# A change to a kernel

A Trainium2 kernel in raw Bass. Each change is traced through the code before it is run; then its result is given, and at the end why.

## The inputs

From the reference program:

~~~python
kernel_name = 'mk_adaln_ffn_d1_seqx_r4_00b0e8'
_drawn_inputs = setup_inputs
def setup_inputs(seed: int=0):
    np.random.seed(seed)
    _w = jnp.asarray
    def _rec_inputs():
        import jax
        import jax.numpy as jnp
        _rk = jax.random.key(seed)
        x = -0.000125 + 0.9999 * jax.random.normal(jax.random.fold_in(_rk, 1), (32, 64, 1024), jnp.float32)
        _lenS = 64 - jax.random.randint(jax.random.fold_in(_rk, 7), (32,), 0, max(1, 64 // 4) + 1, jnp.int32)
        _lenS2 = 64 - jax.random.randint(jax.random.fold_in(_rk, 8), (32,), 0, max(1, 64 // 4) + 1, jnp.int32)
        cond_128 = 0.0061147 + 1.02565 * jax.random.normal(jax.random.fold_in(_rk, 11), (32, 128), jnp.float32)
        fside_S_0 = -0.022604 + 0.987366 * jax.random.normal(jax.random.fold_in(_rk, 12), (64,), jnp.float32)
        return (x, cond_128, fside_S_0)
    x, cond_128, fside_S_0 = _rec_inputs()
    def _L0_cond_setup():
        import jax, jax.numpy as jnp
        import numpy as np
        from jax import lax
        N, C_IN, L = (32, 64, 1024)
        C_OUT, K, GROUPS = (64, 9, 4)
        C_DIM, PAD, STRIDE = (128, 4, 1)
        key = jax.random.key(seed)
        k1, k2, k3, k4, k5 = jax.random.split(key, 5)
        x = jax.random.normal(k1, (N, C_IN, L), dtype=jnp.float32)
        c = jax.random.normal(k2, (N, C_DIM), dtype=jnp.float32)
        weight = jax.random.normal(k3, (C_OUT, C_IN // GROUPS, K), dtype=jnp.float32)
        c_weight = jax.random.normal(k4, (C_OUT, C_DIM), dtype=jnp.float32)
        bias = jax.random.normal(k5, (C_OUT,), dtype=jnp.float32)
        return {'x': x, 'c': c, 'weight': weight, 'c_weight': c_weight, 'bias': bias}
    _L0_cond_all = _L0_cond_setup()
    _L0_cond_in = {k: v for k, v in _L0_cond_all.items() if k in ('weight', 'c_weight')}
    del _L0_cond_all
    def _L0_ffn_setup():
        import jax, jax.numpy as jnp
        import numpy as np
        SCALE = 16.0 / 8.0
        key = jax.random.key(seed)
        ks = jax.random.split(key, 6)
        B, S, IN, OUT, E, R = (4, 512, 1024, 1024, 4, 8)
        x = jax.random.normal(ks[0], (B, S, IN), dtype=jnp.float32)
        W = jax.random.normal(ks[1], (OUT, IN), dtype=jnp.float32) * 0.02
        b = jax.random.normal(ks[2], (OUT,), dtype=jnp.float32) * 0.02
        A = jax.random.normal(ks[3], (E, R, IN), dtype=jnp.float32) * 0.02
        Bm = jax.random.normal(ks[4], (E, OUT, R), dtype=jnp.float32) * 0.02
        Wr = jax.random.normal(ks[5], (E, IN), dtype=jnp.float32) * 0.02
        return {'x': x, 'W': W, 'b': b, 'A': A, 'Bm': Bm, 'Wr': Wr}
    _L0_ffn_all = _L0_ffn_setup()
    _L0_ffn_in = {k: v for k, v in _L0_ffn_all.items() if k in ('W', 'b', 'A', 'Bm', 'Wr')}
    del _L0_ffn_all
    return {'x': x, 'cond_128': cond_128, 'fside_S_0': fside_S_0, 'L0_cond_weight': _L0_cond_in['weight'], 'L0_cond_c_weight': _L0_cond_in['c_weight'], 'L0_ffn_W': _L0_ffn_in['W'], 'L0_ffn_b': _L0_ffn_in['b'], 'L0_ffn_A': _L0_ffn_in['A'], 'L0_ffn_Bm': _L0_ffn_in['Bm'], 'L0_ffn_Wr': _L0_ffn_in['Wr']}
def setup_inputs(seed=0):
    import zlib
    import numpy as np
    out = dict(_drawn_inputs(seed))
    spreads = {}
    factors = {'L0_ffn_b': 30.598}
    for name, (base, spread) in spreads.items():
        noise = np.random.default_rng([zlib.crc32(name.encode()), seed]).standard_normal(out[name].shape)
        drawn = base * np.exp(spread * noise) if base else spread * noise
        out[name] = jnp.asarray(drawn.astype(out[name].dtype))
    for name, factor in factors.items():
        out[name] = (out[name] * factor).astype(out[name].dtype)
    return out
~~~

## The kernel

This version passes the check below.

~~~python
from contextlib import ExitStack
import concourse.bass as bass
from concourse import mybir
F32 = mybir.dt.float32
F32R = mybir.dt.float32r
ALU = mybir.AluOpType
ACT = mybir.ActivationFunctionType
AX_X = mybir.AxisListType.X
P = 128
BANK = 512
UNROLL = 2
LORA_SCALE = 2.0
def adaln_ffn(nc, x, cond, bias, conv_w, c_weight, W, b, A, Bm, Wr, out):
    N, C, L = x.shape
    C_OUT, CI, K = conv_w.shape
    COND = cond.shape[1]
    M = W.shape[0]
    EXPERTS, RANK = A.shape[0], A.shape[1]
    G = C // CI
    O = C_OUT // G
    R = L // P
    HALF = R // 2
    PAIR = P // C
    TILES = N // PAIR
    ER = EXPERTS * RANK
    HEAD = EXPERTS + ER
    COLS = HEAD + M
    MT = M // P
    SPLIT = 354
    BOUNDS = [0, SPLIT, 2 * SPLIT, COLS]
    NB = len(BOUNDS) - 1
    GN = PAIR * G
    RB = BANK // P
    assert C == C_OUT and K == 2 * HALF + 1 and R * CI == P and R * O == P and PAIR == 2
    assert G * P == BANK and R == 2 * RB and COLS - 2 * SPLIT <= BANK and TILES % UNROLL == 0
    LAST = TILES - UNROLL
    G_HI, G_HI2, G_LO, ONES = 0, ER, 2 * ER, 3 * ER
    x_rows = x.rearrange("n c l -> (n c) l")
    out_rows = out.rearrange("n c l -> (n c) l")
    with ExitStack() as ctx:
        def sb(name, shape, dt=F32):
            return ctx.enter_context(nc.sbuf_tensor(name, shape, dt))
        def sem(name):
            return ctx.enter_context(nc.semaphore(name))
        x_sb = sb("x_sb", [P, 2, L])
        y_sb = sb("y_sb", [P, 2, M])
        xt = sb("xt", [P, GN, R, CI])
        xp = sb("xp", [P, GN, P + 1])
        h32 = sb("h32", [P, R, P])
        h_hi = sb("h_hi", [P, 2, R, P], F32R)
        h_lo = sb("h_lo", [P, 2, R, P], F32R)
        w_hi = sb("w_hi", [P, R, COLS], F32R)
        w_lo = sb("w_lo", [P, R, COLS], F32R)
        w_nat = sb("w_nat", [P, MT, L])
        head_nat = sb("head_nat", [HEAD, L])
        toep = sb("toep", [P, 2, G, R, O])
        band = sb("band", [C_OUT, R, 2 * R, CI])
        conv_nat = sb("conv_nat", [C_OUT, CI * K])
        cond_nat = sb("cond_nat", [N, COND])
        cw_nat = sb("cw_nat", [C_OUT, COND])
        cond_t = sb("cond_t", [COND, N + C_OUT])
        bias_sb = sb("bias_sb", [N, C_OUT])
        shift = sb("shift", [N, C_OUT])
        shift_diag = sb("shift_diag", [N, N, C_OUT])
        shift_all = sb("shift_all", [P, N * C_OUT])
        ident = sb("ident", [P, P])
        ones = sb("ones", [N, P])
        bm_nat = sb("bm_nat", [P, MT, EXPERTS, RANK])
        b_nat = sb("b_nat", [P, MT])
        up_nat = sb("up_nat", [P, MT, P])
        up = sb("up", [P, M], F32R)
        gate = sb("gate", [P, 8])
        gates = sb("gates", [P, EXPERTS])
        mixed = sb("mixed", [P, ER])
        mix_parts = sb("mix_parts", [P, P])
        mix_t = sb("mix_t", [P, P], F32R)
        ps = ctx.enter_context(nc.psum_tensor("ps", [P, 8, BANK], F32))
        SETUP_BANKS = [NB, NB + 1, NB + 2]
        PREP = 2 * NB
        x_loaded = [sem(f"x_loaded{i}") for i in range(2)]
        x_copied = sem("x_copied")
        y_stored = [sem(f"y_stored{i}") for i in range(2)]
        w_loaded = [sem(f"w_loaded{i}") for i in range(MT)]
        conv_loaded = sem("conv_loaded")
        cond_loaded = sem("cond_loaded")
        head_loaded = sem("head_loaded")
        up_loaded = sem("up_loaded")
        ident_ready = sem("ident_ready")
        pool_step = sem("pool_step")
        band_ready = sem("band_ready")
        edges_ready = sem("edges_ready")
        fill_step = sem("fill_step")
        up_parts = sem("up_parts")
        setup_done = sem("setup_done")
        act_took = sem("act_took")
        dve_took = sem("dve_took")
        w_hi_ready = sem("w_hi_ready")
        diag_ready = sem("diag_ready")
        turned = sem("turned")
        xt_ready = sem("xt_ready")
        blocked = sem("blocked")
        xp_ready = sem("xp_ready")
        conv_done = sem("conv_done")
        h_ready = sem("h_ready")
        h_hi_ready = sem("h_hi_ready")
        h_lo_ready = sem("h_lo_ready")
        head_done = sem("head_done")
        max_ready = sem("max_ready")
        exp_ready = sem("exp_ready")
        gate_step = sem("gate_step")
        mix_ready = sem("mix_ready")
        mix_turned = sem("mix_turned")
        mix_t_ready = sem("mix_t_ready")
        y_done = sem("y_done")
        y_ready = sem("y_ready")
        GATE_STEPS = 5
        SETUP = [("toep", 0), ("toep", 1), ("cond", 0), ("ctx", 0)]
        SETUP += [("shift", i) for i in range(N * C_OUT // BANK)]
        SETUP += [("head", 0)]
        SETUP += [("w", (mt, half)) for mt in range(MT) for half in range(2)]
        SETUP += [("up", 0), ("up", 1)]
        BY_ACT = ("toep", "cond", "shift", "up")
        def place(kind, index):
            return SETUP.index((kind, index))
        def setup_bank(k):
            return ps[:, SETUP_BANKS[k % 3], :]
        def taken(eng, k):
            mine = SETUP[k][0] in BY_ACT
            n = sum((kind in BY_ACT) == mine for kind, _ in SETUP[:k + 1])
            eng.wait_ge(act_took if mine else dve_took, n)
        def uses(t, buf, ago=0):
            return (t - buf - ago) * 8 + 16
        W_NEED = [0] + [-(-(BOUNDS[i + 1] - HEAD) // P) for i in range(NB)]
        def w_groups(i):
            return range(place("w", (W_NEED[i], 0)), place("w", (W_NEED[i + 1] - 1, 1)) + 1)
        block = ctx.enter_context(nc.Block())
        @block.sync
        def _(sp):
            def load_x(u, row):
                sp.dma_start(x_sb[:, u, :], x_rows[bass.ds(row, P), :]).then_inc(x_loaded[u], 16)
            sp.dma_start(conv_nat[:], conv_w.rearrange("o c k -> o (c k)")).then_inc(conv_loaded, 16)
            load_x(0, 0)
            for mt in range(MT):
                sp.dma_start(w_nat[:, mt, :], W[mt * P:(mt + 1) * P, :]).then_inc(w_loaded[mt], 16)
            load_x(1, P)
            def store(buf, row):
                sp.dma_start(out_rows[bass.ds(row, P), :], y_sb[:, buf, :]).then_inc(y_stored[buf], 16)
            def slot(t, u):
                sp.wait_ge(x_copied, t + 1)
                load_x(u, (t + 2) * P)
                sp.wait_ge(y_ready, t + 1)
                store(u, t * P)
            with sp.Fori(0, LAST // UNROLL) as pair:
                for u in range(UNROLL):
                    slot(pair * UNROLL + u, u)
            for u in range(UNROLL):
                sp.wait_ge(y_ready, LAST + u + 1)
                store(u, (LAST + u) * P)
            for buf in range(2):
                sp.wait_ge(y_stored[buf], 16 * TILES // 2)
        @block.gpsimd
        def _(pool):
            nc.gpsimd.memset(ident[:], 0.0).then_inc(pool_step, 1)
            pool.wait_ge(pool_step, 1)
            nc.gpsimd.affine_select(out=ident[:], in_=ident[:], compare_op=ALU.not_equal, fill=1.0,
                                    base=0, pattern=[[-1, P]], channel_multiplier=1).then_inc(ident_ready, 1)
            nc.gpsimd.memset(band[:], 0.0).then_inc(pool_step, 1)
            pool.wait_ge(pool_step, 2)
            pool.wait_ge(conv_loaded, 16)
            for r in range(R):
                last = nc.gpsimd.tensor_copy(band[:, r, r:r + K, :],
                                             conv_nat[:].rearrange("p (c k) -> p k c", k=K))
                last.then_inc(band_ready, 1)
        @block.tensor
        def _(pe):
            def turn(out_ap, in_ap):
                n = in_ap.shape[0]
                return pe.transpose(out_ap, in_ap, ident[0:n, 0:n])
            def turn_x(u, half):
                bank = ps[:, PREP + half, :]
                src = x_sb[:, u, :].rearrange("p (j r) -> p r j", r=R)
                for i in range(RB):
                    last = turn(bank[:, i * P:(i + 1) * P], src[:, half * RB + i, :])
                last.then_inc(turned, 1)
            def block_x(s):
                for g in range(G):
                    last = turn(ps[:, PREP + s, g * P:(g + 1) * P],
                                xt[:, s * G + g, :, :].rearrange("p r c -> p (r c)"))
                last.then_inc(blocked, 1)
            def convolve(s):
                for g in range(G):
                    for i in range(2):
                        last = pe.matmul(ps[:, PREP + s, g * P:(g + 1) * P], xp[:, s * G + g, i:i + P],
                                         toep[:, i, g, :, :].rearrange("p r o -> p (r o)"),
                                         start=(i == 0), stop=(i == 1))
                last.then_inc(conv_done, 1)
            def product(buf, i, rs):
                a, z = BOUNDS[i], BOUNDS[i + 1]
                acc = ps[:, NB * buf + i, 0:z - a]
                for r in rs:
                    for lhs, rhs in ((h_hi, w_hi), (h_hi, w_lo), (h_lo, w_hi)):
                        last = pe.matmul(acc, lhs[:, buf, r, :], rhs[:, r, a:z],
                                         start=(r == 0 and lhs is h_hi and rhs is w_hi),
                                         stop=(r == R - 1 and lhs is h_lo))
                if rs[-1] == R - 1 and i == 0:
                    last.then_inc(head_done, 1)
            def lora_up(buf, t):
                pe.wait_ge(mix_t_ready, t + 1)
                for i in range(NB):
                    a = max(BOUNDS[i], HEAD)
                    z = BOUNDS[i + 1]
                    pe.matmul(ps[:, NB * buf + i, a - BOUNDS[i]:z - BOUNDS[i]], mix_t[:], up[:, a - HEAD:z - HEAD],
                              start=False, stop=True, skip_group_check=True).then_inc(y_done, 1)
            def setup(k):
                kind, index = SETUP[k]
                bank = setup_bank(k)
                if k >= 3:
                    taken(pe, k - 3)
                if kind == "toep":
                    pe.wait_ge(band_ready, R)
                    for r in range(R):
                        src = band[:, r, index * R:(index + 1) * R, :].rearrange("p l c -> p (l c)")
                        last = turn(bank[:, r * C_OUT:(r + 1) * C_OUT], src)
                elif kind == "cond":
                    pe.wait_ge(cond_loaded, 48)
                    turn(bank[:, 0:N], cond_nat[:])
                    last = turn(bank[:, N:N + C_OUT], cw_nat[:])
                elif kind == "ctx":
                    taken(pe, place("cond", 0))
                    last = pe.matmul(bank[0:N, 0:C_OUT], cond_t[:, 0:N], cond_t[:, N:N + C_OUT],
                                     start=True, stop=True)
                elif kind == "shift":
                    if index == 0:
                        pe.wait_ge(diag_ready, 1)
                        pe.wait_ge(edges_ready, 3)
                    n = BANK // C_OUT
                    last = pe.matmul(bank, ones[:], shift_diag[:, index * n:(index + 1) * n, :]
                                     .rearrange("p n o -> p (n o)"), start=True, stop=True)
                elif kind == "head":
                    pe.wait_ge(head_loaded, 32)
                    src = head_nat[:].rearrange("p (j r) -> p r j", r=R)
                    for r in range(R):
                        last = turn(bank[:, r * HEAD:(r + 1) * HEAD], src[:, r, :])
                elif kind == "w":
                    mt, half = index
                    if half == 0:
                        pe.wait_ge(w_loaded[mt], 16)
                    src = w_nat[:, mt, :].rearrange("p (j r) -> p r j", r=R)
                    for i in range(RB):
                        last = turn(bank[:, i * P:(i + 1) * P], src[:, half * RB + i, :])
                elif kind == "up":
                    if index == 0:
                        pe.wait_ge(up_parts, 5)
                    for i in range(MT // 2):
                        last = turn(bank[:, i * P:(i + 1) * P], up_nat[:, index * MT // 2 + i, :])
                last.then_inc(setup_done, 1)
            pe.wait_ge(ident_ready, 1)
            pe.wait_ge(x_loaded[0], 16)
            turn_x(0, 0)
            turn_x(0, 1)
            setup(place("toep", 0))
            setup(place("toep", 1))
            setup(place("cond", 0))
            pe.wait_ge(xt_ready, 2)
            block_x(0)
            block_x(1)
            setup(place("ctx", 0))
            taken(pe, place("toep", 1))
            pe.wait_ge(edges_ready, 2)
            for s in range(2):
                pe.wait_ge(xp_ready, s + 1)
                convolve(s)
            for k in range(place("shift", 0), place("w", (0, 0))):
                setup(k)
            def tile(t, u, first=False, last=False):
                buf, nxt = u, 1 - u
                for i in range(NB):
                    for rs in ((0, 1), (2, 3), (4, 5), (6, 7)):
                        step = (i, rs[0])
                        if first and rs[0] == 0:
                            for k in w_groups(i):
                                setup(k)
                            taken(pe, w_groups(i)[-1])
                        if step == (0, 0):
                            pe.wait_ge(h_lo_ready, t + 1)
                        product(buf, i, rs)
                        if first and step == (2, 4):
                            setup(place("up", 0))
                            setup(place("up", 1))
                        if step == (2, 4):
                            pe.wait_ge(h_ready, 2 * t + 2)
                            pe.wait_ge(mix_ready, t + 1)
                            if not last:
                                pe.wait_ge(h_ready, 2 * t + 4)
                            turn(ps[:, PREP, 0:P], mix_parts[:]).then_inc(mix_turned, 1)
                        if last:
                            continue
                        if step == (0, 0):
                            pe.wait_ge(x_loaded[nxt], uses(t + 1, nxt))
                            if not first:
                                pe.wait_ge(mix_t_ready, t)
                            turn_x(nxt, 0)
                        if step == (0, 2):
                            pe.wait_ge(h_ready, 2 * t + 2)
                            turn_x(nxt, 1)
                        if step == (0, 6):
                            pe.wait_ge(xt_ready, 2 * t + 4)
                            block_x(0)
                            block_x(1)
                        if step == (1, 2):
                            pe.wait_ge(xp_ready, 2 * t + 3)
                            convolve(0)
                        if step == (1, 6):
                            pe.wait_ge(xp_ready, 2 * t + 4)
                            convolve(1)
                if first:
                    taken(pe, place("up", 1))
                lora_up(buf, t)
            tile(0, 0, first=True)
            tile(1, 1)
            with pe.Fori(1, LAST // UNROLL) as pair:
                for u in range(UNROLL):
                    tile(pair * UNROLL + u, u)
            for u in range(UNROLL):
                tile(LAST + u, u, last=(u == UNROLL - 1))
        @block.scalar
        def _(act):
            act.dma_start(cond_nat[:], cond).then_inc(cond_loaded, 16)
            act.dma_start(cw_nat[:], c_weight).then_inc(cond_loaded, 16)
            act.dma_start(bias_sb[:], bias.rearrange("(a o) -> a o", a=1).broadcast_to([N, C_OUT])).then_inc(cond_loaded, 16)
            act.dma_start(head_nat[0:EXPERTS, :], Wr).then_inc(head_loaded, 16)
            act.dma_start(head_nat[EXPERTS:HEAD, :], A.rearrange("e r l -> (e r) l")).then_inc(head_loaded, 16)
            for e in range(EXPERTS):
                act.dma_start(bm_nat[:, :, e, :], Bm[e].rearrange("(m p) r -> p m r", p=P)).then_inc(up_loaded, 16)
            act.dma_start(b_nat[:], b.rearrange("(m p) -> p m", p=P), allow_slow_non_contiguous=True).then_inc(up_loaded, 16)
            def take_blocks(s, n):
                act.wait_ge(blocked, n)
                src = ps[:, PREP + s, :].rearrange("p (g j) -> p g j", g=G)
                nc.scalar.copy(xp[0:P // 2, s * G:(s + 1) * G, 1:P + 1], src[0:P // 2])
                nc.scalar.copy(xp[P // 2:P, s * G:(s + 1) * G, 0:P], src[P // 2:P]).then_inc(xp_ready, 1)
            def copy_x(t, u):
                act.wait_ge(x_loaded[u], uses(t, u))
                if not isinstance(t, int) or t >= 2:
                    act.wait_ge(y_stored[u], uses(t, u, 2))
                nc.scalar.copy(y_sb[:, u, :], x_sb[:, u, :]).then_inc(x_copied, 1)
            def round_h(buf, t):
                act.wait_ge(h_ready, 2 * t + 2)
                nc.scalar.copy(h_hi[:, buf, :, :], h32[:]).then_inc(h_hi_ready, 1)
            def setup(k):
                kind, index = SETUP[k]
                bank = setup_bank(k)
                act.wait_ge(setup_done, k + 1)
                if kind == "toep":
                    nc.scalar.copy(toep[:, index, :, :, :].rearrange("p g r o -> p r g o"),
                                   bank.rearrange("p (r g o) -> p r g o", r=R, g=G)).then_inc(act_took, 1)
                elif kind == "cond":
                    nc.scalar.copy(cond_t[:], bank[:, 0:N + C_OUT]).then_inc(act_took, 1)
                elif kind == "shift":
                    nc.scalar.copy(shift_all[:, index * BANK:(index + 1) * BANK], bank).then_inc(act_took, 1)
                elif kind == "head":
                    nc.scalar.copy(w_hi[:, :, 0:HEAD],
                                   bank[:, 0:R * HEAD].rearrange("p (r c) -> p r c", r=R)).then_inc(w_hi_ready, 1)
                elif kind == "w":
                    mt, half = index
                    a = HEAD + mt * P
                    nc.scalar.copy(w_hi[:, half * RB:(half + 1) * RB, a:a + P],
                                   bank.rearrange("p (r c) -> p r c", r=RB)).then_inc(w_hi_ready, 1)
                elif kind == "up":
                    nc.scalar.copy(up[:, index * BANK:(index + 1) * BANK], bank).then_inc(act_took, 1)
            setup(place("toep", 0))
            setup(place("toep", 1))
            setup(place("cond", 0))
            take_blocks(0, 1)
            take_blocks(1, 2)
            copy_x(0, 0)
            for k in range(place("shift", 0), place("w", (0, 0))):
                setup(k)
            round_h(0, 0)
            for k in w_groups(0):
                setup(k)
            def tile(t, u, first=False, last=False):
                buf = u
                if not last:
                    take_blocks(0, 2 * t + 3)
                    take_blocks(1, 2 * t + 4)
                if first:
                    for k in w_groups(1):
                        setup(k)
                act.wait_ge(max_ready, t + 1)
                nc.scalar.activation(gate[:, 4:4 + EXPERTS], ps[:, NB * buf, 0:EXPERTS], ACT.Exp,
                                     bias=gate[:, 0:1], accum_out=gate[:, 1:2]).then_inc(exp_ready, 1)
                if not last:
                    round_h(1 - buf, t + 1)
                    copy_x(t + 1, 1 - buf)
                if first:
                    for k in w_groups(2):
                        setup(k)
                    setup(place("up", 0))
                    setup(place("up", 1))
                act.wait_ge(mix_turned, t + 1)
                nc.scalar.copy(mix_t[:], ps[:, PREP, 0:P]).then_inc(mix_t_ready, 1)
            tile(0, 0, first=True)
            tile(1, 1)
            with act.Fori(1, LAST // UNROLL) as pair:
                for u in range(UNROLL):
                    tile(pair * UNROLL + u, u)
            for u in range(UNROLL):
                tile(LAST + u, u, last=(u == UNROLL - 1))
        @block.vector
        def _(dve):
            def take_x(half, n):
                dve.wait_ge(turned, n)
                slot = (half * RB + HALF) % R
                nc.vector.tensor_copy(xt[:, :, slot:slot + RB, :].rearrange("p n r c -> p r n c"),
                                      ps[:, PREP + half, :].rearrange("p (r n c) -> p r n c", r=RB, n=GN)
                                      ).then_inc(xt_ready, 1)
            def take_conv(s, n, t):
                dve.wait_ge(conv_done, n)
                if isinstance(t, int):
                    add = shift_all[:, (t * PAIR + s) * C_OUT:(t * PAIR + s + 1) * C_OUT]
                else:
                    add = shift_all[:, bass.ds(t * (PAIR * C_OUT) + s * C_OUT, C_OUT)]
                add = add.rearrange("p (r g o) -> p r g o", r=1, g=G).broadcast_to([P, R, G, O])
                nc.vector.tensor_tensor(h32[:, :, s * C_OUT:(s + 1) * C_OUT].rearrange("p r (g o) -> p r g o", g=G),
                                        ps[:, PREP + s, :].rearrange("p (g r o) -> p r g o", g=G, r=R),
                                        add, ALU.add).then_inc(h_ready, 1)
            def split_h(buf, t):
                dve.wait_ge(h_hi_ready, t + 1)
                nc.vector.tensor_tensor(h_lo[:, buf, :, :], h32[:], h_hi[:, buf, :, :].bitcast(F32),
                                        ALU.subtract).then_inc(h_lo_ready, 1)
            def setup(k):
                kind, index = SETUP[k]
                bank = setup_bank(k)
                if kind == "ctx":
                    dve.wait_ge(setup_done, k + 1)
                    nc.vector.tensor_tensor(shift[:], bank[0:N, 0:C_OUT], bias_sb[:], ALU.add).then_inc(dve_took, 1)
                    dve.wait_ge(dve_took, 1)
                    dve.wait_ge(ident_ready, 1)
                    nc.vector.tensor_tensor(
                        shift_diag[:],
                        shift[:].rearrange("p (n o) -> p n o", n=1).broadcast_to([N, N, C_OUT]),
                        ident[0:N, 0:N].rearrange("p (n o) -> p n o", o=1).broadcast_to([N, N, C_OUT]),
                        ALU.mult).then_inc(diag_ready, 1)
                elif kind == "head":
                    dve.wait_ge(w_hi_ready, 1)
                    nc.vector.tensor_tensor(w_lo[:, :, 0:HEAD], bank[:, 0:R * HEAD].rearrange("p (r c) -> p r c", r=R),
                                            w_hi[:, :, 0:HEAD].bitcast(F32), ALU.subtract).then_inc(dve_took, 1)
                elif kind == "w":
                    mt, half = index
                    a = HEAD + mt * P
                    dve.wait_ge(w_hi_ready, 2 + 2 * mt + half)
                    rs = slice(half * RB, (half + 1) * RB)
                    nc.vector.tensor_tensor(w_lo[:, rs, a:a + P], bank.rearrange("p (r c) -> p r c", r=RB),
                                            w_hi[:, rs, a:a + P].bitcast(F32), ALU.subtract).then_inc(dve_took, 1)
            def up_columns():
                bm = bm_nat[:].rearrange("p m e r -> p m (e r)")
                bb = b_nat[:].rearrange("p (m a) -> p m a", a=1)
                dve.wait_ge(up_loaded, 16 * (EXPERTS + 1))
                dve.wait_ge(fill_step, 3)
                nc.vector.tensor_copy(up_nat[:, :, G_HI:G_HI + ER].bitcast(F32R), bm).then_inc(up_parts, 1)
                nc.vector.tensor_copy(up_nat[:, :, G_LO:G_LO + ER].bitcast(F32R), bm).then_inc(up_parts, 1)
                nc.vector.tensor_copy(up_nat[:, :, ONES:ONES + 1].bitcast(F32R), bb).then_inc(up_parts, 1)
                dve.wait_ge(up_parts, 3)
                nc.vector.tensor_tensor(up_nat[:, :, G_HI2:G_HI2 + ER], bm, up_nat[:, :, G_HI:G_HI + ER],
                                        ALU.subtract).then_inc(up_parts, 1)
                nc.vector.tensor_tensor(up_nat[:, :, ONES + 1:ONES + 2], bb, up_nat[:, :, ONES:ONES + 1],
                                        ALU.subtract).then_inc(up_parts, 1)
            nc.vector.memset(xp[0:P // 2, :, 0:1], 0.0).then_inc(edges_ready, 1)
            nc.vector.memset(xp[P // 2:P, :, P:P + 1], 0.0).then_inc(edges_ready, 1)
            nc.vector.memset(ones[:], 1.0).then_inc(edges_ready, 1)
            nc.vector.memset(mix_parts[:, ONES:P], 0.0).then_inc(fill_step, 1)
            nc.vector.memset(up_nat[:, :, ONES:P], 0.0).then_inc(fill_step, 1)
            dve.wait_ge(fill_step, 1)
            nc.vector.memset(mix_parts[:, ONES:ONES + 2], 1.0).then_inc(fill_step, 1)
            take_x(0, 1)
            take_x(1, 2)
            setup(place("ctx", 0))
            dve.wait_ge(act_took, 3 + N * C_OUT // BANK)
            take_conv(0, 1, 0)
            take_conv(1, 2, 0)
            setup(place("head", 0))
            split_h(0, 0)
            for k in w_groups(0):
                setup(k)
            def gating(buf, t):
                logits = ps[:, NB * buf, 0:EXPERTS]
                down = ps[:, NB * buf, EXPERTS:HEAD].rearrange("p (e r) -> p e r", e=EXPERTS)
                base = t * GATE_STEPS
                dve.wait_ge(head_done, t + 1)
                nc.vector.tensor_reduce(gate[:, 0:1], logits, AX_X, ALU.max, negate=True).then_inc(max_ready, 1)
                dve.wait_ge(exp_ready, t + 1)
                nc.vector.reciprocal(gate[:, 2:3], gate[:, 1:2]).then_inc(gate_step, 1)
                dve.wait_ge(gate_step, base + 1)
                nc.vector.tensor_scalar(gates[:], gate[:, 4:4 + EXPERTS], gate[:, 2:3], LORA_SCALE,
                                        ALU.mult, ALU.mult).then_inc(gate_step, 1)
                dve.wait_ge(gate_step, base + 2)
                nc.vector.tensor_tensor(mixed[:].rearrange("p (e r) -> p e r", e=EXPERTS), down,
                                        gates[:].rearrange("p (e r) -> p e r", r=1)
                                        .broadcast_to([P, EXPERTS, RANK]), ALU.mult).then_inc(gate_step, 1)
                dve.wait_ge(gate_step, base + 3)
                nc.vector.tensor_copy(mix_parts[:, G_HI:G_HI + ER].bitcast(F32R), mixed[:]).then_inc(gate_step, 1)
                nc.vector.tensor_copy(mix_parts[:, G_HI2:G_HI2 + ER].bitcast(F32R), mixed[:]).then_inc(gate_step, 1)
                dve.wait_ge(gate_step, base + 5)
                nc.vector.tensor_tensor(mix_parts[:, G_LO:G_LO + ER], mixed[:], mix_parts[:, G_HI:G_HI + ER],
                                        ALU.subtract).then_inc(mix_ready, 1)
            def finish(t, u):
                buf = u
                dve.wait_ge(x_copied, t + 1)
                for i in range(NB):
                    a, z = max(BOUNDS[i], HEAD), BOUNDS[i + 1]
                    dve.wait_ge(y_done, NB * t + i + 1)
                    last = nc.vector.tensor_tensor(y_sb[:, buf, a - HEAD:z - HEAD],
                                                   ps[:, NB * buf + i, a - BOUNDS[i]:z - BOUNDS[i]],
                                                   y_sb[:, buf, a - HEAD:z - HEAD], ALU.add)
                last.then_inc(y_ready, 1)
            def tile(t, u, first=False, last=False):
                buf = u
                if not last:
                    take_x(0, 2 * t + 3)
                    take_x(1, 2 * t + 4)
                if first:
                    for k in w_groups(1):
                        setup(k)
                if not last:
                    take_conv(0, 2 * t + 3, t + 1)
                gating(buf, t)
                if not last:
                    take_conv(1, 2 * t + 4, t + 1)
                    split_h(1 - buf, t + 1)
                if first:
                    for k in w_groups(2):
                        setup(k)
                    up_columns()
                finish(t, u)
            tile(0, 0, first=True)
            tile(1, 1)
            with dve.Fori(1, LAST // UNROLL) as pair:
                for u in range(UNROLL):
                    tile(pair * UNROLL + u, u)
            for u in range(UNROLL):
                tile(LAST + u, u, last=(u == UNROLL - 1))
_INS = ['x', 'cond_128', 'fside_S_0', 'L0_cond_weight', 'L0_cond_c_weight', 'L0_ffn_W', 'L0_ffn_b',
        'L0_ffn_A', 'L0_ffn_Bm', 'L0_ffn_Wr']
_OUTS = [((32, 64, 1024), 'float32')]
def kernel(**inputs):
    import numpy as _np
    import concourse.bacc as _bacc
    from concourse import mybir as _mybir
    from concourse.bass_utils import run_bass_kernel_spmd as _run
    nc = _bacc.Bacc("TRN2", target_bir_lowering=False, num_devices=1)
    arrays, args = {}, []
    for name in _INS:
        a = _np.ascontiguousarray(inputs[name])
        arrays[f"in_{name}_dram"] = a
        args.append(nc.dram_tensor(f"in_{name}_dram", a.shape, _mybir.dt.from_np(a.dtype), kind="ExternalInput").ap())
    for i, (shape, dtype) in enumerate(_OUTS):
        dt = _mybir.dt.from_np(_np.dtype(dtype))
        args.append(nc.dram_tensor(f"out_{i}_dram", shape, dt, kind="ExternalOutput").ap())
    adaln_ffn(nc, *args)
    r = _run(nc, [arrays], core_ids=[0])
    got = tuple(r.results[0][f"out_{i}_dram"] for i in range(len(_OUTS)))
    return got[0]
~~~

## The check

Each version is built for the chip and then run in the instruction-level simulator with its race detector on. The run must end, and the outputs must be finite and agree with the reference within bounds. A version can fail by a data race, a semaphore race, a deadlock, NaN or inf, wrong values, a read of memory that it has not written, or a refusal by the build. The simulator fills memory that was never written with NaN and refuses most reads of bytes that still belong to an earlier tile. The race detector takes semaphore waits and drains, with what follows from them, as order. Queue order serves between TensorE's matmuls and transposes, except in the row-tile case below; on another engine it does not order a compute instruction's write after an earlier compute instruction's read, whatever the distance. It also counts as data races, when nothing orders them, two engines on one PSUM bank and 32-partition quadrant, reads included; two matmuls from different row tiles of one tiling mode into one bank and quadrant; and two Pool instructions in which different Q7 cores both read or both write the same 16 partitions, the cores being counted from each operand's start partition. A wait on an engine's compute instruction covers its earlier compute instructions. Most reads of SBUF or PSUM bytes last written under another tensor's name are refused, padding included.

## Change 1, to the kernel above

~~~diff
--- before.py
+++ after.py
@@ -44,7 +44,7 @@
             return ctx.enter_context(nc.semaphore(name))
         x_sb = sb("x_sb", [P, 2, L])
         y_sb = sb("y_sb", [P, 2, M])
-        xt = sb("xt", [P, GN, R, CI])
+        xr = sb("xr", [P, R, P + 1])
         xp = sb("xp", [P, GN, P + 1])
         h32 = sb("h32", [P, R, P])
         h_hi = sb("h_hi", [P, 2, R, P], F32R)
@@ -54,7 +54,7 @@
         w_nat = sb("w_nat", [P, MT, L])
         head_nat = sb("head_nat", [HEAD, L])
         toep = sb("toep", [P, 2, G, R, O])
-        band = sb("band", [C_OUT, R, 2 * R, CI])
+        band = sb("band", [C_OUT, R, 2, CI, R])
         conv_nat = sb("conv_nat", [C_OUT, CI * K])
         cond_nat = sb("cond_nat", [N, COND])
         cw_nat = sb("cw_nat", [C_OUT, COND])
@@ -96,10 +96,8 @@
         dve_took = sem("dve_took")
         w_hi_ready = sem("w_hi_ready")
         diag_ready = sem("diag_ready")
-        turned = sem("turned")
-        xt_ready = sem("xt_ready")
-        blocked = sem("blocked")
-        xp_ready = sem("xp_ready")
+        xr_ready = sem("xr_ready")
+        xp_loaded = sem("xp_loaded")
         conv_done = sem("conv_done")
         h_ready = sem("h_ready")
         h_hi_ready = sem("h_hi_ready")
@@ -134,20 +132,25 @@
         def w_groups(i):
             return range(place("w", (W_NEED[i], 0)), place("w", (W_NEED[i + 1] - 1, 1)) + 1)
         block = ctx.enter_context(nc.Block())
+        def move_x(eng):
+            for i in range(GN):
+                eng.dma_start(xp[:, i, :], xr[i * CI:(i + 1) * CI, :, :]).then_inc(xp_loaded, 16)
         @block.sync
         def _(sp):
             def load_x(u, row):
                 sp.dma_start(x_sb[:, u, :], x_rows[bass.ds(row, P), :]).then_inc(x_loaded[u], 16)
-            sp.dma_start(conv_nat[:], conv_w.rearrange("o c k -> o (c k)")).then_inc(conv_loaded, 16)
             load_x(0, 0)
             for mt in range(MT):
                 sp.dma_start(w_nat[:, mt, :], W[mt * P:(mt + 1) * P, :]).then_inc(w_loaded[mt], 16)
-            load_x(1, P)
+                if mt == 2:
+                    load_x(1, P)
             def store(buf, row):
                 sp.dma_start(out_rows[bass.ds(row, P), :], y_sb[:, buf, :]).then_inc(y_stored[buf], 16)
             def slot(t, u):
                 sp.wait_ge(x_copied, t + 1)
                 load_x(u, (t + 2) * P)
+                sp.wait_ge(xr_ready, t + 3)
+                move_x(sp)
                 sp.wait_ge(y_ready, t + 1)
                 store(u, t * P)
             with sp.Fori(0, LAST // UNROLL) as pair:
@@ -164,29 +167,11 @@
             pool.wait_ge(pool_step, 1)
             nc.gpsimd.affine_select(out=ident[:], in_=ident[:], compare_op=ALU.not_equal, fill=1.0,
                                     base=0, pattern=[[-1, P]], channel_multiplier=1).then_inc(ident_ready, 1)
-            nc.gpsimd.memset(band[:], 0.0).then_inc(pool_step, 1)
-            pool.wait_ge(pool_step, 2)
-            pool.wait_ge(conv_loaded, 16)
-            for r in range(R):
-                last = nc.gpsimd.tensor_copy(band[:, r, r:r + K, :],
-                                             conv_nat[:].rearrange("p (c k) -> p k c", k=K))
-                last.then_inc(band_ready, 1)
         @block.tensor
         def _(pe):
             def turn(out_ap, in_ap):
                 n = in_ap.shape[0]
                 return pe.transpose(out_ap, in_ap, ident[0:n, 0:n])
-            def turn_x(u, half):
-                bank = ps[:, PREP + half, :]
-                src = x_sb[:, u, :].rearrange("p (j r) -> p r j", r=R)
-                for i in range(RB):
-                    last = turn(bank[:, i * P:(i + 1) * P], src[:, half * RB + i, :])
-                last.then_inc(turned, 1)
-            def block_x(s):
-                for g in range(G):
-                    last = turn(ps[:, PREP + s, g * P:(g + 1) * P],
-                                xt[:, s * G + g, :, :].rearrange("p r c -> p (r c)"))
-                last.then_inc(blocked, 1)
             def convolve(s):
                 for g in range(G):
                     for i in range(2):
@@ -217,10 +202,10 @@
                 if k >= 3:
                     taken(pe, k - 3)
                 if kind == "toep":
-                    pe.wait_ge(band_ready, R)
+                    pe.wait_ge(band_ready, 2 * R)
                     for r in range(R):
-                        src = band[:, r, index * R:(index + 1) * R, :].rearrange("p l c -> p (l c)")
-                        last = turn(bank[:, r * C_OUT:(r + 1) * C_OUT], src)
+                        last = turn(bank[:, r * C_OUT:(r + 1) * C_OUT],
+                                    band[:, r, index, :, :].rearrange("p c l -> p (c l)"))
                 elif kind == "cond":
                     pe.wait_ge(cond_loaded, 48)
                     turn(bank[:, 0:N], cond_nat[:])
@@ -255,64 +240,40 @@
                         last = turn(bank[:, i * P:(i + 1) * P], up_nat[:, index * MT // 2 + i, :])
                 last.then_inc(setup_done, 1)
             pe.wait_ge(ident_ready, 1)
-            pe.wait_ge(x_loaded[0], 16)
-            turn_x(0, 0)
-            turn_x(0, 1)
-            setup(place("toep", 0))
-            setup(place("toep", 1))
-            setup(place("cond", 0))
-            pe.wait_ge(xt_ready, 2)
-            block_x(0)
-            block_x(1)
-            setup(place("ctx", 0))
-            taken(pe, place("toep", 1))
-            pe.wait_ge(edges_ready, 2)
-            for s in range(2):
-                pe.wait_ge(xp_ready, s + 1)
+            for k in range(place("w", (0, 0))):
+                setup(k)
+            pe.wait_ge(xp_loaded, 16 * GN)
+            for s in range(PAIR):
                 convolve(s)
-            for k in range(place("shift", 0), place("w", (0, 0))):
+            for k in w_groups(0):
                 setup(k)
             def tile(t, u, first=False, last=False):
-                buf, nxt = u, 1 - u
+                buf = u
                 for i in range(NB):
-                    for rs in ((0, 1), (2, 3), (4, 5), (6, 7)):
-                        step = (i, rs[0])
-                        if first and rs[0] == 0:
-                            for k in w_groups(i):
-                                setup(k)
-                            taken(pe, w_groups(i)[-1])
-                        if step == (0, 0):
-                            pe.wait_ge(h_lo_ready, t + 1)
-                        product(buf, i, rs)
-                        if first and step == (2, 4):
+                    ahead = list(w_groups(i + 1)) if first and i + 1 < NB else []
+                    if first:
+                        taken(pe, w_groups(i)[-1])
+                    if i == 0:
+                        pe.wait_ge(h_lo_ready, t + 1)
+                    for r in range(R):
+                        product(buf, i, (r,))
+                        if ahead:
+                            setup(ahead.pop(0))
+                        if first and (i, r) == (2, 3):
                             setup(place("up", 0))
                             setup(place("up", 1))
-                        if step == (2, 4):
-                            pe.wait_ge(h_ready, 2 * t + 2)
-                            pe.wait_ge(mix_ready, t + 1)
-                            if not last:
-                                pe.wait_ge(h_ready, 2 * t + 4)
-                            turn(ps[:, PREP, 0:P], mix_parts[:]).then_inc(mix_turned, 1)
-                        if last:
-                            continue
-                        if step == (0, 0):
-                            pe.wait_ge(x_loaded[nxt], uses(t + 1, nxt))
+                        if (i, r) == (1, 0) and not last:
+                            pe.wait_ge(xp_loaded, 16 * GN * (t + 2))
                             if not first:
                                 pe.wait_ge(mix_t_ready, t)
-                            turn_x(nxt, 0)
-                        if step == (0, 2):
-                            pe.wait_ge(h_ready, 2 * t + 2)
-                            turn_x(nxt, 1)
-                        if step == (0, 6):
-                            pe.wait_ge(xt_ready, 2 * t + 4)
-                            block_x(0)
-                            block_x(1)
-                        if step == (1, 2):
-                            pe.wait_ge(xp_ready, 2 * t + 3)
                             convolve(0)
-                        if step == (1, 6):
-                            pe.wait_ge(xp_ready, 2 * t + 4)
+                        if (i, r) == (1, 4) and not last:
                             convolve(1)
+                        if (i, r) == (2, 5):
+                            if not last:
+                                pe.wait_ge(h_ready, 2 * t + 3)
+                            pe.wait_ge(mix_ready, t + 1)
+                            turn(ps[:, PREP, 0:P], mix_parts[:]).then_inc(mix_turned, 1)
                 if first:
                     taken(pe, place("up", 1))
                 lora_up(buf, t)
@@ -325,21 +286,18 @@
                 tile(LAST + u, u, last=(u == UNROLL - 1))
         @block.scalar
         def _(act):
+            act.dma_start(conv_nat[:], conv_w.rearrange("o c k -> o (c k)")).then_inc(conv_loaded, 16)
             act.dma_start(cond_nat[:], cond).then_inc(cond_loaded, 16)
             act.dma_start(cw_nat[:], c_weight).then_inc(cond_loaded, 16)
             act.dma_start(bias_sb[:], bias.rearrange("(a o) -> a o", a=1).broadcast_to([N, C_OUT])).then_inc(cond_loaded, 16)
-            act.dma_start(head_nat[0:EXPERTS, :], Wr).then_inc(head_loaded, 16)
-            act.dma_start(head_nat[EXPERTS:HEAD, :], A.rearrange("e r l -> (e r) l")).then_inc(head_loaded, 16)
-            for e in range(EXPERTS):
-                act.dma_start(bm_nat[:, :, e, :], Bm[e].rearrange("(m p) r -> p m r", p=P)).then_inc(up_loaded, 16)
-            act.dma_start(b_nat[:], b.rearrange("(m p) -> p m", p=P), allow_slow_non_contiguous=True).then_inc(up_loaded, 16)
-            def take_blocks(s, n):
-                act.wait_ge(blocked, n)
-                src = ps[:, PREP + s, :].rearrange("p (g j) -> p g j", g=G)
-                nc.scalar.copy(xp[0:P // 2, s * G:(s + 1) * G, 1:P + 1], src[0:P // 2])
-                nc.scalar.copy(xp[P // 2:P, s * G:(s + 1) * G, 0:P], src[P // 2:P]).then_inc(xp_ready, 1)
+            def reorder_x(t, u):
+                act.wait_ge(x_loaded[u], uses(t, u))
+                if not isinstance(t, int) or t > 0:
+                    act.wait_ge(xp_loaded, 16 * GN * t)
+                src = x_sb[:, u, :].rearrange("p (b r) -> p r b", r=R)
+                nc.scalar.copy(xr[:, 0:HALF, 1:P + 1], src[:, HALF:R, :])
+                nc.scalar.copy(xr[:, HALF:R, 0:P], src[:, 0:HALF, :]).then_inc(xr_ready, 1)
             def copy_x(t, u):
-                act.wait_ge(x_loaded[u], uses(t, u))
                 if not isinstance(t, int) or t >= 2:
                     act.wait_ge(y_stored[u], uses(t, u, 2))
                 nc.scalar.copy(y_sb[:, u, :], x_sb[:, u, :]).then_inc(x_copied, 1)
@@ -367,22 +325,28 @@
                                    bank.rearrange("p (r c) -> p r c", r=RB)).then_inc(w_hi_ready, 1)
                 elif kind == "up":
                     nc.scalar.copy(up[:, index * BANK:(index + 1) * BANK], bank).then_inc(act_took, 1)
-            setup(place("toep", 0))
-            setup(place("toep", 1))
-            setup(place("cond", 0))
-            take_blocks(0, 1)
-            take_blocks(1, 2)
+            reorder_x(0, 0)
+            act.wait_ge(edges_ready, 2)
+            act.wait_ge(xr_ready, 1)
+            move_x(act)
+            act.dma_start(head_nat[0:EXPERTS, :], Wr).then_inc(head_loaded, 16)
+            act.dma_start(head_nat[EXPERTS:HEAD, :], A.rearrange("e r l -> (e r) l")).then_inc(head_loaded, 16)
+            for e in range(EXPERTS):
+                act.dma_start(bm_nat[:, :, e, :], Bm[e].rearrange("(m p) r -> p m r", p=P)).then_inc(up_loaded, 16)
+            act.dma_start(b_nat[:], b.rearrange("(m p) -> p m", p=P), allow_slow_non_contiguous=True).then_inc(up_loaded, 16)
+            for k in range(place("w", (0, 0))):
+                if SETUP[k][0] != "ctx":
+                    setup(k)
             copy_x(0, 0)
-            for k in range(place("shift", 0), place("w", (0, 0))):
-                setup(k)
             round_h(0, 0)
             for k in w_groups(0):
                 setup(k)
-            def tile(t, u, first=False, last=False):
+            reorder_x(1, 1)
+            act.wait_ge(conv_done, 2)
+            act.wait_ge(xr_ready, 2)
+            move_x(act)
+            def tile(t, u, first=False, last=False, ahead=True):
                 buf = u
-                if not last:
-                    take_blocks(0, 2 * t + 3)
-                    take_blocks(1, 2 * t + 4)
                 if first:
                     for k in w_groups(1):
                         setup(k)
@@ -392,6 +356,8 @@
                 if not last:
                     round_h(1 - buf, t + 1)
                     copy_x(t + 1, 1 - buf)
+                if ahead:
+                    reorder_x(t + 2, buf)
                 if first:
                     for k in w_groups(2):
                         setup(k)
@@ -405,15 +371,9 @@
                 for u in range(UNROLL):
                     tile(pair * UNROLL + u, u)
             for u in range(UNROLL):
-                tile(LAST + u, u, last=(u == UNROLL - 1))
+                tile(LAST + u, u, last=(u == UNROLL - 1), ahead=False)
         @block.vector
         def _(dve):
-            def take_x(half, n):
-                dve.wait_ge(turned, n)
-                slot = (half * RB + HALF) % R
-                nc.vector.tensor_copy(xt[:, :, slot:slot + RB, :].rearrange("p n r c -> p r n c"),
-                                      ps[:, PREP + half, :].rearrange("p (r n c) -> p r n c", r=RB, n=GN)
-                                      ).then_inc(xt_ready, 1)
             def take_conv(s, n, t):
                 dve.wait_ge(conv_done, n)
                 if isinstance(t, int):
@@ -456,7 +416,7 @@
                 bm = bm_nat[:].rearrange("p m e r -> p m (e r)")
                 bb = b_nat[:].rearrange("p (m a) -> p m a", a=1)
                 dve.wait_ge(up_loaded, 16 * (EXPERTS + 1))
-                dve.wait_ge(fill_step, 3)
+                dve.wait_ge(fill_step, 4)
                 nc.vector.tensor_copy(up_nat[:, :, G_HI:G_HI + ER].bitcast(F32R), bm).then_inc(up_parts, 1)
                 nc.vector.tensor_copy(up_nat[:, :, G_LO:G_LO + ER].bitcast(F32R), bm).then_inc(up_parts, 1)
                 nc.vector.tensor_copy(up_nat[:, :, ONES:ONES + 1].bitcast(F32R), bb).then_inc(up_parts, 1)
@@ -465,15 +425,19 @@
                                         ALU.subtract).then_inc(up_parts, 1)
                 nc.vector.tensor_tensor(up_nat[:, :, ONES + 1:ONES + 2], bb, up_nat[:, :, ONES:ONES + 1],
                                         ALU.subtract).then_inc(up_parts, 1)
-            nc.vector.memset(xp[0:P // 2, :, 0:1], 0.0).then_inc(edges_ready, 1)
-            nc.vector.memset(xp[P // 2:P, :, P:P + 1], 0.0).then_inc(edges_ready, 1)
+            nc.vector.memset(xr[:, 0:HALF, 0:1], 0.0).then_inc(edges_ready, 1)
+            nc.vector.memset(xr[:, HALF:R, P:P + 1], 0.0).then_inc(edges_ready, 1)
             nc.vector.memset(ones[:], 1.0).then_inc(edges_ready, 1)
             nc.vector.memset(mix_parts[:, ONES:P], 0.0).then_inc(fill_step, 1)
+            nc.vector.memset(band[:], 0.0).then_inc(fill_step, 1)
+            dve.wait_ge(fill_step, 2)
+            nc.vector.memset(mix_parts[:, ONES:ONES + 2], 1.0).then_inc(fill_step, 1)
+            taps = conv_nat[:].rearrange("p (c k) -> p c k", k=K)
+            dve.wait_ge(conv_loaded, 16)
+            for r in range(R):
+                nc.vector.tensor_copy(band[:, r, 0, :, r:R], taps[:, :, 0:R - r]).then_inc(band_ready, 1)
+                nc.vector.tensor_copy(band[:, r, 1, :, 0:r + 1], taps[:, :, R - r:K]).then_inc(band_ready, 1)
             nc.vector.memset(up_nat[:, :, ONES:P], 0.0).then_inc(fill_step, 1)
-            dve.wait_ge(fill_step, 1)
-            nc.vector.memset(mix_parts[:, ONES:ONES + 2], 1.0).then_inc(fill_step, 1)
-            take_x(0, 1)
-            take_x(1, 2)
             setup(place("ctx", 0))
             dve.wait_ge(act_took, 3 + N * C_OUT // BANK)
             take_conv(0, 1, 0)
@@ -515,9 +479,6 @@
                 last.then_inc(y_ready, 1)
             def tile(t, u, first=False, last=False):
                 buf = u
-                if not last:
-                    take_x(0, 2 * t + 3)
-                    take_x(1, 2 * t + 4)
                 if first:
                     for k in w_groups(1):
                         setup(k)
~~~

### Trace

1. Hunks in order.
- `xt` becomes `xr` [P, R, P+1] (4128 bytes per partition against 4096), and `band` becomes [C_OUT, R, 2, CI, R] at the same size.
- `turned`, `xt_ready`, `blocked` and `xp_ready` go. `xr_ready` and `xp_loaded` come.
- `move_x` adds eight SBUF-to-SBUF DMAs. SP loses the conv load, moves `load_x(1, P)` earlier, and `slot` calls `move_x(sp)`.
- Pool loses the band build.
- PE loses `turn_x` and `block_x`. "toep" reads the new band. The start-up runs setups 0 to 8, convolves, then runs `w_groups(0)`. `tile` prepares the next w group with one `setup` per r, and moves the convolutions.
- ACT gains the conv load and `reorder_x`, and issues the first two moves.
- DVE gains the band build, changes the `fill_step` counts, and loses `take_x`.

2. Numbers. R=8, HALF=4, G=4, CI=16, GN=8, TILES=16, HEAD=36, COLS=1060. SETUP indices: toep 0-1, cond 2, ctx 3, shift 4-7 (2048/512=4), head 8, w 9-24, up 25-26. W_NEED is [0, ceil(318/128)=3, ceil(672/128)=6, ceil(1024/128)=8]. So `w_groups(0)` is 9-14, `w_groups(1)` is 15-20 and `w_groups(2)` is 21-24.

3. Is the new band the same Toeplitz? For row r, window position l = r+k. Half 0 holds l=r..7 from `taps[:, :, 0:R - r]`. Half 1 holds l-8 = 0..r from `taps[:, :, R - r:K]`, which is r+1 taps. At r=0 that is 8 and 1, at r=7 it is 1 and 8. The transpose puts c*8+l on partitions. `move_x` walks 16 channels by 8 rows, also giving c*8+l. Slots 0-3 take residues 4-7 at columns 1:129 and slots 4-7 take residues 0-3 at columns 0:128, with zeros in the remaining columns. The values agree.

4. Are the DMA operands legal? `xp[:, i, :]` is [128,129] and `xr[i*CI:(i+1)*CI, :, :]` is [16,8,129], both 16512 elements. Each side takes partitions from dim 0 alone, so the Trainium skill's warning about later dims stepping partitions is not met. Whether the builder accepts unequal shapes with equal counts is not stated. This remains a small doubt.

5. Initialisation and fill counts. `fill_step`: the `mix_parts` memset and the band memset give 2, the wait is 2, the ones memset gives 3, and `up_nat` gives 4, matching `dve.wait_ge(fill_step, 4)`. `band_ready` gets 16, matching `2 * R`. The `xr` edges are covered by `act.wait_ge(edges_ready, 2)` before the first move. `conv_loaded` reaches 16 from the ACT load. These close.

6. Can xr be overwritten while a move reads it? `reorder_x(t + 2)` waits for `16 * GN * (t + 2)`, so moves 0..t+1 are complete. Move t+2 is issued after `xr_ready` t+3, so one batch is in flight and the full count is unambiguous. For xp, `reorder_x(t + 2)` follows `round_h(1 - buf, t + 1)`, which waits h_ready 2t+4, hence conv_done 2t+4. The early move of tile 1 has `act.wait_ge(conv_done, 2)`. This closes.

7. x_sb: `copy_x` lost its load wait, but the matching `reorder_x` on ACT waited earlier. `load_x` of t+2 waits x_copied t+1, and that increment follows `reorder_x(t)`. This closes.

8. Start-up on PE: k=4 waits `taken(pe, 1)`, so both toep halves are copied before convolving. k=6 needs ctx, and DVE runs it after the band build. k=8 needs shift 5. Then xp_loaded 128 comes from ACT's first move, issued before its setups. Convolution feeds `take_conv`, `round_h` and DVE's head setup. k=11 needs head taken, which DVE reaches after `take_conv(1, 2, 0)`. No cycle here.

9. Tile 0, i=0 on PE: `taken(pe, 14)`, h_lo_ready 1, then r=0..5 each run `setup(15..20)`, waiting on 12..17. ACT reaches `w_groups(1)` after `reorder_x(1, 1)` and its move, whose waits (x_loaded[1], xp_loaded 128, conv_done 2, xr_ready 2) are already satisfiable. DVE's `w_groups(1)` is first in its tile. So 15-20 proceed.

10. Tile 0, i=1 on PE: `ahead` is [21, 22, 23, 24].
- r=0: `setup(21)` needs 18 taken, then xp_loaded 256, then `convolve(0)`, giving conv_done 3.
- r=1: `setup(22)` needs 19.
- r=2: `setup(23)` needs 20.
- r=3: `setup(24)` calls `taken(pe, 21)`. Entry 21 is "w", not in BY_ACT, so the wait is on `dve_took` for ctx, head and w 9..21, which is 15.
- r=4: only now does `convolve(1)` give conv_done 4.

11. Who gives dve_took 15? DVE's tile 0 order is `w_groups(1)` (bringing dve_took to 1+1+6+6 = 14), `take_conv(0, 3, 1)`, `gating(0)`, `take_conv(1, 4, 1)`, `split_h`, then `w_groups(2)`. `take_conv(1, ...)` holds at `dve.wait_ge(conv_done, n)` with n=4. Entry 21 is behind it on the same queue. So DVE needs conv_done 4 from PE, and PE at r=3 needs dve_took 15 from DVE.

12. Could another engine break it? ACT must also copy 21 to `w_hi` before DVE can. Its `w_groups(2)` comes after `round_h(1 - buf, t + 1)`, which waits h_ready 4, itself the result of that same `take_conv(1)`. ACT is in the cycle too. `dve_took` is incremented only in DVE's `setup`, so nothing else supplies the missing count.

13. Is gating able to finish before the stop? head_done comes after i=0, r=7, ACT gives exp_ready, and gating, with `take_conv(0, 3, 1)` ahead of it, needs no PE work later than `convolve(0)` at i=1, r=0. So DVE does arrive at `take_conv(1)`, with three setup banks already full by 21, 22 and 23. The old code ran both convolutions in i=1 before calling `setup` for group 2 at i=2, so its fourth setup could wait for DVE.

14. Weighing. The cycle in steps 10-12 is fixed by program order on PE, ACT and DVE and holds on every schedule, in the first tile. The accesses traced up to there are ordered. The unequal DMA shapes are the one possible earlier refusal and are less likely. The forecast is a deadlock: PE waiting for dve_took 15 while DVE waits for conv_done 4.

Verdict before the run: it deadlocks (chance of passing: 3 in 100).

### Result

The version deadlocked.

~~~text
DeadlockException: Deadlock detected!
simulate(): machine quiescent with 50 timeline(s) still parked — deadlock:
  core 0 I-1180: parked on SemWait { wait: SyncWait { sync_type: semaphore, id: 130, ant_name: Some("conv_done"), wait_mode: sem_ge_imm, wait_value: Some(4), wait_reg: None }, receive_overhead_ns: 7 }
  core 0 I-1431: parked on SemWait { wait: SyncWait { sync_type: semaphore, id: 96, ant_name: Some("barrier_Pool_Activation_PE_DVE_SP_gather"), wait_mode: sem_ge_imm, wait_value: Some(4), wait_reg: None }, receive_overhead_ns: 8 }
  core 0 I-338: parked on SemWait { wait: SyncWait { sync_type: semaphore, id: 125, ant_name: Some("dve_took"), wait_mode: sem_ge_imm, wait_value: Some(15), wait_reg: None }, receive_overhead_ns: 29 }
[cut]
~~~

## Trying a fix

Steps 10 to 12 found it. I-1180 is parked on conv_done 4, the wait of `take_conv(1, 4, 1)`, and I-431's neighbour in the printed list, the SemWait on dve_took 15, matches `taken(pe, 21)` inside `setup(24)`. `convolve(1)` must precede that setup, at r=2.

~~~diff
--- before.py
+++ after.py
@@ -268,5 +268,5 @@
                                 pe.wait_ge(mix_t_ready, t)
                             convolve(0)
-                        if (i, r) == (1, 4) and not last:
+                        if (i, r) == (1, 2) and not last:
                             convolve(1)
                         if (i, r) == (2, 5):
~~~

At r=2 `setup(23)` needs only entry 20, which DVE and ACT finish in `w_groups(1)`, and `convolve(1)` then gives conv_done 4 before `setup(24)`. DVE and ACT can reach entry 21. Counts and memory stay the same. The second convolution bank is already free through h_lo_ready. A race or a later wait, hidden by the first stop, is the remaining risk, though the waits recounted over later tiles close. Chance of passing: 88 in 100.

The patched version passed the check.

The run confirms that the order closes in the simulator; the patched version was not run on a chip. The patch cures the fault, with setups 21 to 24 still ahead. It gives up two products between the convolutions, in every tile but the last, which has no convolutions. r=0, r=1, or r=3 ahead of the setup would serve too. "I-431's neighbour" is false: I-338 holds that wait. "needs only entry 20" is false: `setup(23)` also waits `w_loaded[7]`, issued at the start.

## Why change 1 failed

The deciding rule comes from the code: each engine takes its stream in order, so a count that can come only from behind a wait that itself needs that count, directly or through other engines, never comes. The Trainium skill's hang guide lists unsatisfiable semaphore waits as a cause of hangs, so a chip would hang too (not run). Before the change, setups 21 to 24 ran at the head of the third bank's products, after both convolutions of the first tile's loop.

The trace in hindsight. The forecast was right, by the real cause, and steps 10 to 12 decided it. The message prints the awaited counts; that DVE stands at 14 and that ACT sits in the same cycle come from the code. The result settles the doubt of step 4: the build accepted the [128,129] and [16,8,129] DMA sides, and the patched version passed with those lines unchanged. That pass also bears out steps 3 and 5 to 7 in the simulator. No second fault showed.

To carry over. When setup work is moved ahead between products, count the free banks and find where each consumer drains them: each setup that needs a drained bank must follow every PE instruction that the draining engine waits for earlier in its own stream.
